# Channel phase: reordering of the early loads on the sync queue, the moment and root steps on Vector and Pool, and the x sums on TensorE

A Trainium2 kernel in raw Bass, reviewed for correctness before it was run.

## The reference

~~~python
import numpy as np
import jax
import jax.numpy as jnp
def _softmax(x, axis=-1):
    return jax.nn.softmax(x, axis=axis)
def _gelu(x):
    return jax.nn.gelu(x, approximate=True)
def _silu(x):
    return jax.nn.silu(x)
def _sigmoid(x):
    return jax.nn.sigmoid(x)
def _layernorm(x, axis=-1, eps=1e-05):
    m = jnp.mean(x, axis=axis, keepdims=True)
    v = jnp.var(x, axis=axis, keepdims=True)
    return (x - m) / jnp.sqrt(v + eps)
def _scatter_add(tgt, idx, src, axis=0):
    return tgt.at[idx].add(src)
def _segment_sum(src, seg, n):
    return jax.ops.segment_sum(src, seg, n)
kernel_name = 'mk_xattn_ffn_d2_seqx_r4_59361c'
def setup_inputs(seed: int=0):
    np.random.seed(seed)
    _w = jnp.asarray
    def _rec_inputs():
        import jax
        import jax.numpy as jnp
        _rk = jax.random.key(seed)
        x = -0.000125 + 0.9999 * jax.random.normal(jax.random.fold_in(_rk, 1), (8, 256, 1024), jnp.float32)
        _lenS = 256 - jax.random.randint(jax.random.fold_in(_rk, 7), (8,), 0, max(1, 256 // 4) + 1, jnp.int32)
        _lenS2 = 256 - jax.random.randint(jax.random.fold_in(_rk, 8), (8,), 0, max(1, 256 // 4) + 1, jnp.int32)
        _ctx_4096P = jax.random.normal(jax.random.fold_in(_rk, 11), (8, 16, 1024), jnp.float32)
        _ctx_4096c = jax.random.dirichlet(jax.random.fold_in(_rk, 511), 0.3 * jnp.ones((16,), jnp.float32), (8, 256))
        _ctx_4096t = jnp.einsum('bsk,bkd->bsd', _ctx_4096c, _ctx_4096P)
        _ctx_4096t = _ctx_4096t * jax.lax.rsqrt(jnp.mean(jnp.square(_ctx_4096t)) + 1e-12) * 0.953939
        ctx_4096 = -1.52775e-05 + 0.999936 * (_ctx_4096t + 0.3 * jax.random.normal(jax.random.fold_in(_rk, 611), (8, 256, 1024), jnp.float32))
        return (x, ctx_4096)
    x, ctx_4096 = _rec_inputs()
    def _L0_xattn_setup():
        import jax, jax.numpy as jnp
        import numpy as np
        import math
        EPS = 1e-05
        LAMBDA = 0.6
        def _crucial_k(C):
            f = math.floor(LAMBDA * C)
            return f + f % 2
        def _conv1d(y, w):
            return jax.lax.conv_general_dilated(y, w, window_strides=(1,), padding=((3, 3),), dimension_numbers=('NCH', 'OIH', 'NCH'))
        def _norm_active(z, gamma, beta):
            mu = jnp.mean(z, axis=(0, 2), keepdims=True)
            var = jnp.mean((z - mu) ** 2, axis=(0, 2), keepdims=True)
            zn = (z - mu) * jax.lax.rsqrt(var + EPS)
            zn = zn * gamma.reshape(1, -1, 1) + beta.reshape(1, -1, 1)
            return jax.nn.sigmoid(jax.nn.relu(zn))
        key = jax.random.key(seed)
        k1, k2, k3 = jax.random.split(key, 3)
        B, C, L = (32, 64, 1024)
        x = jax.random.normal(k1, (B, C, L), dtype=jnp.float32)
        channel_map = jax.random.normal(k2, (B, C, L), dtype=jnp.float32)
        fan_in = 2 * 7
        bound = 1.0 / math.sqrt(fan_in)
        conv_w = jax.random.uniform(k3, (1, 2, 7), jnp.float32, -bound, bound)
        bn_gamma = jnp.ones((1,), jnp.float32)
        bn_beta = jnp.zeros((1,), jnp.float32)
        return {'x': x, 'channel_map': channel_map, 'conv_w': conv_w, 'bn_gamma': bn_gamma, 'bn_beta': bn_beta}
    _L0_xattn_all = _L0_xattn_setup()
    _L0_xattn_in = {k: v for k, v in _L0_xattn_all.items() if k in ('conv_w', 'bn_gamma', 'bn_beta')}
    del _L0_xattn_all
    def _L0_ffn_setup():
        import jax, jax.numpy as jnp
        import numpy as np
        ALPHA = 32
        R = 16
        SCALING = ALPHA / R
        key = jax.random.key(seed)
        k1, k2, k3, k4 = jax.random.split(key, 4)
        B_, S, D = (4, 512, 1024)
        H, r, O = (8, R, 1024)
        x = jax.random.normal(k1, (B_, S, D), dtype=jnp.float32)
        A = jax.random.normal(k2, (H, r, D), dtype=jnp.float32) * 0.02
        Bm = jax.random.normal(k3, (H, O, r), dtype=jnp.float32) * 0.02
        Wr = jax.random.normal(k4, (H, D), dtype=jnp.float32) * 0.02
        br = jnp.zeros((H,), dtype=jnp.float32)
        return {'x': x, 'A': A, 'B': Bm, 'Wr': Wr, 'br': br}
    _L0_ffn_all = _L0_ffn_setup()
    _L0_ffn_in = {k: v for k, v in _L0_ffn_all.items() if k in ('A', 'B', 'Wr', 'br')}
    del _L0_ffn_all
    def _L1_xattn_setup():
        import jax, jax.numpy as jnp
        import numpy as np
        key = jax.random.key(seed)
        k1, k2 = jax.random.split(key)
        B, Lq, Lk, D = (16, 256, 512, 1024)
        query = jax.random.normal(k1, (B, Lq, D), dtype=jnp.float32)
        key_t = jax.random.normal(k2, (B, Lk, D), dtype=jnp.float32)
        return {'query': query, 'key': key_t}
    _L1_xattn_all = _L1_xattn_setup()
    _L1_xattn_in = {k: v for k, v in _L1_xattn_all.items() if k in ()}
    del _L1_xattn_all
    def _L1_ffn_setup():
        import jax, jax.numpy as jnp
        import numpy as np
        D_IN = 1024
        D_OUT = 1024
        RANK = 16
        NUM_EXPERTS = 8
        TOP_K = 2
        SCALING = 32.0 / RANK
        key = jax.random.key(seed)
        ks = jax.random.split(key, 6)
        x = jax.random.normal(ks[0], (4, 512, D_IN), dtype=jnp.float32)
        W_base = jax.random.normal(ks[1], (D_OUT, D_IN), dtype=jnp.float32) * (1.0 / np.sqrt(D_IN))
        b_base = jax.random.normal(ks[2], (D_OUT,), dtype=jnp.float32) * 0.01
        W_router = jax.random.normal(ks[3], (NUM_EXPERTS, D_IN), dtype=jnp.float32) * 0.01
        A_stack = jax.random.uniform(ks[4], (NUM_EXPERTS, RANK, D_IN), dtype=jnp.float32, minval=-1.0, maxval=1.0) * (1.0 / np.sqrt(D_IN))
        B_stack = jax.random.normal(ks[5], (NUM_EXPERTS, D_OUT, RANK), dtype=jnp.float32) * 0.02
        return {'x': x, 'W_base': W_base, 'b_base': b_base, 'W_router': W_router, 'A_stack': A_stack, 'B_stack': B_stack}
    _L1_ffn_all = _L1_ffn_setup()
    _L1_ffn_in = {k: v for k, v in _L1_ffn_all.items() if k in ('W_base', 'b_base', 'W_router', 'A_stack', 'B_stack')}
    del _L1_ffn_all
    return {'x': x, 'ctx_4096': ctx_4096, 'L0_xattn_conv_w': _L0_xattn_in['conv_w'], 'L0_xattn_bn_gamma': _L0_xattn_in['bn_gamma'], 'L0_xattn_bn_beta': _L0_xattn_in['bn_beta'], 'L0_ffn_A': _L0_ffn_in['A'], 'L0_ffn_B': _L0_ffn_in['B'], 'L0_ffn_Wr': _L0_ffn_in['Wr'], 'L0_ffn_br': _L0_ffn_in['br'], 'L1_ffn_W_base': _L1_ffn_in['W_base'], 'L1_ffn_b_base': _L1_ffn_in['b_base'], 'L1_ffn_W_router': _L1_ffn_in['W_router'], 'L1_ffn_A_stack': _L1_ffn_in['A_stack'], 'L1_ffn_B_stack': _L1_ffn_in['B_stack']}
def reference(x, ctx_4096, L0_xattn_conv_w, L0_xattn_bn_gamma, L0_xattn_bn_beta, L0_ffn_A, L0_ffn_B, L0_ffn_Wr, L0_ffn_br, L1_ffn_W_base, L1_ffn_b_base, L1_ffn_W_router, L1_ffn_A_stack, L1_ffn_B_stack):
    import jax
    import jax.numpy as jnp
    def _L0_xattn_ref(x, channel_map, conv_w, bn_gamma, bn_beta):
        import jax, jax.numpy as jnp
        import numpy as np
        import math
        EPS = 1e-05
        LAMBDA = 0.6
        def _crucial_k(C):
            f = math.floor(LAMBDA * C)
            return f + f % 2
        def _conv1d(y, w):
            return jax.lax.conv_general_dilated(y, w, window_strides=(1,), padding=((3, 3),), dimension_numbers=('NCH', 'OIH', 'NCH'))
        def _norm_active(z, gamma, beta):
            mu = jnp.mean(z, axis=(0, 2), keepdims=True)
            var = jnp.mean((z - mu) ** 2, axis=(0, 2), keepdims=True)
            zn = (z - mu) * jax.lax.rsqrt(var + EPS)
            zn = zn * gamma.reshape(1, -1, 1) + beta.reshape(1, -1, 1)
            return jax.nn.sigmoid(jax.nn.relu(zn))
        B, C, L = x.shape
        k = _crucial_k(C)
        cm = jnp.moveaxis(channel_map, 1, 2)
        _, topk_idx = jax.lax.top_k(cm, k)
        b_idx = jnp.arange(B)[:, None, None]
        l_idx = jnp.arange(L)[None, :, None]
        mask = jnp.zeros((B, L, C), x.dtype).at[b_idx, l_idx, topk_idx].set(1.0)
        crucial_channels = jnp.moveaxis(mask, 2, 1)
        subcrucial_channels = 1.0 - crucial_channels
        crucial_features = crucial_channels * x
        subcrucial_features = subcrucial_channels * x
        c_max = jnp.max(crucial_features, axis=1, keepdims=True)
        c_avg = jnp.mean(crucial_features, axis=1, keepdims=True) * (C / k)
        s_max = jnp.max(subcrucial_features, axis=1, keepdims=True)
        s_avg = jnp.mean(subcrucial_features, axis=1, keepdims=True) * (C / (C - k))
        crucial_x = jnp.concatenate([c_max, c_avg], axis=1)
        subcrucial_x = jnp.concatenate([s_max, s_avg], axis=1)
        A_S1 = _norm_active(_conv1d(crucial_x, conv_w), bn_gamma, bn_beta)
        A_S2 = _norm_active(_conv1d(subcrucial_x, conv_w), bn_gamma, bn_beta)
        return crucial_features * A_S1 + subcrucial_features * A_S2
    def _L0_ffn_ref(x, A, B, Wr, br):
        import jax, jax.numpy as jnp
        import numpy as np
        ALPHA = 32
        R = 16
        SCALING = ALPHA / R
        H = A.shape[0]
        router_logits = jnp.einsum('bsd,hd->bsh', x, Wr) + br
        scores = H * jax.nn.softmax(router_logits, axis=-1)
        low = jnp.einsum('bsd,hrd->bshr', x, A)
        out = jnp.einsum('bshr,hor,bsh->bso', low, B, scores)
        return SCALING * out
    def _L1_xattn_ref(query, key):
        import jax, jax.numpy as jnp
        import numpy as np
        a = jnp.einsum('bqd,bkd->bqk', query, key)
        e = jax.nn.softmax(a, axis=-1)
        c = jnp.einsum('bqk,bkd->bqd', e, key)
        return c
    def _L1_ffn_ref(x, W_base, b_base, W_router, A_stack, B_stack):
        import jax, jax.numpy as jnp
        import numpy as np
        D_IN = 1024
        D_OUT = 1024
        RANK = 16
        NUM_EXPERTS = 8
        TOP_K = 2
        SCALING = 32.0 / RANK
        orig_shape = x.shape
        xf = x.reshape(-1, D_IN)
        logits = xf @ W_router.T
        probs = jax.nn.softmax(logits, axis=-1)
        topk_p, topk_i = jax.lax.top_k(probs, TOP_K)
        topk_p = topk_p / jnp.sum(topk_p, axis=-1, keepdims=True)
        combine = jnp.sum(jax.nn.one_hot(topk_i, NUM_EXPERTS, dtype=xf.dtype) * topk_p[..., None], axis=1)
        h = jnp.einsum('nd,erd->ner', xf, A_stack)
        h = h * combine[..., None]
        lora_out = jnp.einsum('ner,eor->no', h, B_stack) * SCALING
        base_out = xf @ W_base.T + b_base
        out = base_out + lora_out
        return out.reshape(orig_shape[:-1] + (D_OUT,))
    x = x + _L0_xattn_ref(_layernorm(x, axis=-1), ctx_4096, L0_xattn_conv_w, L0_xattn_bn_gamma, L0_xattn_bn_beta)
    x = x + _L0_ffn_ref(_layernorm(x, axis=-1), L0_ffn_A, L0_ffn_B, L0_ffn_Wr, L0_ffn_br)
    x = x + _L1_xattn_ref(_layernorm(x, axis=-1), ctx_4096)
    x = x + _L1_ffn_ref(_layernorm(x, axis=-1), L1_ffn_W_base, L1_ffn_b_base, L1_ffn_W_router, L1_ffn_A_stack, L1_ffn_B_stack)
    return x
_drawn_inputs = setup_inputs
def setup_inputs(seed=0):
    import zlib
    import numpy as np
    out = dict(_drawn_inputs(seed))
    spreads = {'L0_ffn_br': (0.0, 0.1)}
    factors = {'L1_ffn_b_base': 8.0}
    for name, (base, spread) in spreads.items():
        noise = np.random.default_rng([zlib.crc32(name.encode()), seed]).standard_normal(out[name].shape)
        drawn = base * np.exp(spread * noise) if base else spread * noise
        out[name] = jnp.asarray(drawn.astype(out[name].dtype))
    for name, factor in factors.items():
        out[name] = (out[name] * factor).astype(out[name].dtype)
    return out
~~~

## The kernel before

This version passed the check below.

Parts that the change does not touch are left out, as marked.

~~~python
from contextlib import ExitStack
import concourse.bass as bass
from concourse import mybir
ALU = mybir.AluOpType
ACT = mybir.ActivationFunctionType
AX_X = mybir.AxisListType.X
F32 = mybir.dt.float32
F16 = mybir.dt.float16
BF16 = mybir.dt.bfloat16
P = 128
B = 8
C = 256
D = 1024
CH = C // P
DC = D // P
NT = B * CH
HALF = 512
TOP = 154
TAPS = 7
H = 8
R = 16
HR = H * R
WA = HR + H
EPS_LN = 1e-5
EPS_BN = 1e-5
WS = 64.0
LORA = 2.0
KS = 1.0 / 256.0
WINDOW = 8
AIM = 149.6
QUANTILE, DENSITY = 0.213, 0.39
NEAR_ENOUGH = 13.0
FOLDS = 4
LINKS_A_ROUND = 70
TAKEN = -3.4028234663852886e38
def rounds(eng, n):
    yield 0
    if n > 1:
        with eng.Fori(1, n) as i:
            yield i
def after(tile):
# ... lines 42 to 45 left out
def build_kernel(nc, x, ctx_in, conv_w, bn_gamma, bn_beta, A0, B0, Wr0, br0, W_base, b_base, Wr1, A1, B1, out):
    stack = ExitStack()
    with stack:
        def sb(name, shape, dt=F32, scope=stack):
            return scope.enter_context(nc.sbuf_tensor(name, shape, dt))
        def ps(name, shape, scope, dt=F32):
            return scope.enter_context(nc.psum_tensor(name, shape, dt))
        def sem(name):
            return stack.enter_context(nc.semaphore(name))
# ... lines 55 to 79 left out
def phase_channels(nc, sb, ps, sem, sems, env):
# ... lines 81 to 85 left out
    with scope:
# ... lines 87 to 162 left out
            d = {"hi": down_hi[i], "lo": down_lo[i]}
            return lambda part, half: d[part][:, 4 * half:4 * half + 4, c0:c1]
        def into_up(i):
            d = {"hi": up_hi[i], "lo": up_lo[i]}
            return lambda part, half: d[part][:, half * HALF:(half + 1) * HALF].rearrange("p (c n) -> p c n", c=4)
        items = []
        for i, (a, w, bm) in enumerate(((env["A0"], env["Wr0"], env["B0"]), (env["A1"], env["Wr1"], env["B1"]))):
            items.append((a.rearrange("h r d -> (h r) d"), HR, P, into_down(i, 0, HR), None))
            items.append((w, H, H, into_down(i, HR, WA), None))
            items.append((bm.rearrange("h (c p) r -> p c h r", p=P), P, P, into_up(i), "up"))
        arrived, per_slot = [], [0, 0]
        for n, item in enumerate(items):
            per_slot[n % 2] += 16 * (DC if item[4] == "up" else 1)
            arrived.append(per_slot[n % 2])
        def steps(eng, step, links=None):
            for b in (0, 1):
                step(0, b, b, True, True)
            if links is not None:
                entry = links["base"] + links["n"]
            with eng.Fori(1, B // 2 - 1) as g:
                if links is not None:
                    links["base"], links["n"] = entry + (g - 1) * LINKS_A_ROUND, 0
                for j in range(2):
                    step(g, j, 2, True, True)
            if links is not None:
                assert links["n"] == LINKS_A_ROUND, links["n"]
                links["base"], links["n"] = entry + (B // 2 - 2) * LINKS_A_ROUND, 0
            step(B // 2 - 1, 0, 2, True, True)
            step(B // 2 - 1, 1, 2, True, False)
            step(B // 2, 0, 2, False, False)
            step(B // 2, 1, 2, False, False)
        def before(g, j):
            return (g, 0) if j == 1 else (g - 1, 1)
        def next_to(g, j):
            return (g, 1) if j == 0 else (g + 1, 0)
        block = scope.enter_context(nc.Block())
        @block.sync
        def _(sp):
            sp.dma_start(taps[:, :], env["conv_w"].rearrange("a c t -> (a c t)").partition_broadcast(P)).then_inc(taps_in, 16)
            sp.dma_start(env["br_bc"][:, :], env["br0"].partition_broadcast(P)).then_inc(small_in, 16)
            sp.dma_start(env["bias_bc"][:, :], env["b_base"].partition_broadcast(P)).then_inc(small_in, 16)
            sp.dma_start(bn[:, 0:1], env["bn_gamma"].partition_broadcast(P)).then_inc(small_in, 16)
            sp.dma_start(bn[:, 1:2], env["bn_beta"].partition_broadcast(P)).then_inc(small_in, 16)
            def load_weights(n):
                src, rows, _, _, kind = items[n]
                s = n % 2
                sp.wait_ge(w_turned[s], n // 2)
                if kind == "up":
                    for c in range(DC):
                        sp.dma_start(w_in[s][:, c * P:(c + 1) * P].rearrange("p (h r) -> p h r", h=H),
                                     src[:, c]).then_inc(w_loaded[s], 16)
                else:
                    sp.dma_start(w_in[s][0:rows, :], src).then_inc(w_loaded[s], 16)
            def load(b, j, first=False):
                for h in range(CH):
                    if not first:
                        sp.wait_ge(c_turned, 4 * b - 4)
                    sp.dma_start(c_in[j][h][:, :], ctx_in[b, h * P:(h + 1) * P, :]).then_inc(c_loaded[j][h], 16)
                for h in range(CH):
                    if not first:
                        sp.wait_ge(x_normed, CH * b - CH)
                    sp.dma_start(x_in[j][h][:, :], x[b, h * P:(h + 1) * P, :]).then_inc(x_loaded[j][h], 16)
            for n in range(2):
                load_weights(n)
            load(1, 1, True)
            for n in range(2, len(items)):
                load_weights(n)
            with sp.Fori(1, B // 2) as g:
                for j in range(2):
                    load(2 * g + j, j)
        @block.scalar
        def _(act):
            for h in range(CH):
                act.dma_start(c_in[0][h][:, :], ctx_in[0, h * P:(h + 1) * P, :]).then_inc(c_loaded[0][h], 16)
                act.dma_start(x_in[0][h][:, :], x[0, h * P:(h + 1) * P, :]).then_inc(x_loaded[0][h], 16)
            def hi_parts(n):
                _, _, cols, dest, _ = items[n]
                s = n % 2
                act.wait_ge(w_turned[s], n // 2 + 1)
                for half in range(2):
                    src = w_ps[:, half * HALF:(half + 1) * HALF].rearrange("p (c n) -> p c n", c=4)[:, :, 0:cols]
                    last = act.activation(dest("hi", half), src, ACT.Copy, scale=WS)
                last.then_inc(w_hi, 1)
            def count(g, j, i, behind=2, here=False):
                act.wait_ge(aimed[j], 5 * g + i + 1)
                for u in range(DC):
                    last = act.activation(compared[j][:, u, :], keys[j][:, u, :], ACT.Sign, bias=lower[j][:, u:u + 1],
                                          accum_out=signs[j][:, u:u + 1])
                last.then_inc(counted[j], 1)
                if behind < 2 and here and 4 * j + i < len(items):
                    hi_parts(4 * j + i)
            def copy_keys(b, j):
                for n in range(4):
                    act.wait_ge(c_turned, 4 * b + n + 1)
                    act.activation(keys[j][:, 2 * n:2 * n + 2, :],
                                   c_ps[:, (n % 2) * HALF:(n % 2 + 1) * HALF].rearrange("p (u c) -> p u c", u=2),
                                   ACT.Copy, scale=KS).then_inc(keys_copied, 1)
            def copy_x(b, j):
                for n in range(4):
                    act.wait_ge(x_turned, 4 * b + n + 1)
                    act.activation(xt[j][:, 2 * n:2 * n + 2, :],
                                   x_ps[:, (n % 2) * HALF:(n % 2 + 1) * HALF].rearrange("p (u c) -> p u c", u=2),
                                   ACT.Copy).then_inc(xt_copied, 1)
            def normalise(b, j):
                act.wait_ge(x_shift, 3 * b + 3)
                act.wait_ge(x_turned, 4 * b)
                for h in range(CH):
                    act.activation(xn[h][:, :], x_in[j][h][:, :], ACT.Identity, bias=shift[:, h:h + 1],
                                   scale=rs[:, h:h + 1]).then_inc(x_normed, 1)
            def step(g, j, behind, here, ahead):
                b = 2 * g + j
                old = behind >= 1 and (here or j == 0)
                if here:
                    act.wait_ge(keys_copied, 4 * b + 4)
                    count(g, j, 0, behind, here)
                if old:
                    count(*before(g, j), 4)
                if here:
                    count(g, j, 1, behind, here)
                    if behind >= 2:
                        act.wait_ge(split, b - 1)
                    copy_x(b, j)
                    count(g, j, 2, behind, here)
                if ahead:
                    normalise(b + 1, (j + 1) % 2)
                if here:
                    count(g, j, 3, behind, here)
                if old:
                    act.wait_ge(proven, b)
                    act.dma_start(mask[:, b - 1, :, :], taken[:, :, :]).then_inc(mask_stored, 16)
                if ahead:
                    copy_keys(b + 1, (j + 1) % 2)
            normalise(0, 0)
            copy_keys(0, 0)
            steps(act, step)
            act.wait_ge(mask_stored, 16 * B)
            act.wait_ge(z_act_in, 1)
            act.activation(coef[:, :, :], zc[:, :, :], ACT.Sigmoid).then_inc(z_act, 1)
        @block.gpsimd
        def _(pool):
            pool.memset(ident[:, :], 0.0).then_inc(const_ready, 1)
            pool.memset(wide[:, :], 0.0).then_inc(const_ready, 1)
            pool.memset(ones[:, :], 1.0).then_inc(const_ready, 1)
            pool.memset(minus_half[:, :], -0.5).then_inc(const_ready, 1)
            pool.memset(half_power[:, :], 0.5).then_inc(const_ready, 1)
            pool.memset(ones16[:, :], 1.0).then_inc(const_ready, 1)
            for k in range(8):
                pool.memset(order[:, :, k:k + 1], k + 1.0).then_inc(const_ready, 1)
            pool.wait_ge(const_ready, 14)
            pool.affine_select(out=ident[:, :], in_=ident[:, :], compare_op=ALU.not_equal, fill=1.0, base=0,
                               pattern=[[-1, P]], channel_multiplier=1).then_inc(const_ready, 1)
            pool.affine_select(out=wide[:, :], in_=wide[:, :], compare_op=ALU.not_equal, fill=1.0,
                               base=131, pattern=[[-1, 384 + TAPS - 1]], channel_multiplier=1).then_inc(const_ready, 1)
            pool.wait_ge(const_ready, 16)
            def square(g, j):
                for h in range(CH):
                    wait_alone(pool, const_ready, (c_loaded[j][h], 16 * g + 16), (moments, 2 * g + j))
                    pool.tensor_tensor(c_sq[h][:, :], c_in[j][h][:, :], c_in[j][h][:, :], ALU.mult).then_inc(squared, 1)
            def root(b, j):
                wait_alone(pool, const_ready, (spread, b + 1))
                pool.tensor_tensor(sd[j][:, :], v1[j][:, :], half_power[:, :], ALU.pow).then_inc(rooted, 1)
            def scale_and_shift(b):
                wait_alone(pool, const_ready, (x_stats, b + 1))
                pool.tensor_scalar(ve[:, :], mv[:, :, 1], EPS_LN, None, ALU.add).then_inc(x_eps, 1)
                wait_alone(pool, const_ready, (x_eps, b + 1), (x_normed, CH * b))
                pool.tensor_tensor(rs[:, :], ve[:, :], minus_half[:, :], ALU.pow).then_inc(x_rstd, 1)
                pool.tensor_scalar(minus_mean[:, :], mv[:, :, 0], -1.0, None, ALU.mult).then_inc(x_rstd, 1)
                wait_alone(pool, const_ready, (x_rstd, 2 * b + 2))
                pool.tensor_tensor(shift[:, :], minus_mean[:, :], rs[:, :], ALU.mult).then_inc(x_shift, 1)
                pool.tensor_copy(rstd_x[:, bass.ts(b, CH)], rs[:, :]).then_inc(x_shift, 1)
                pool.tensor_copy(mean_x[:, bass.ts(b, CH)], mv[:, :, 0]).then_inc(x_shift, 1)
            def gather(b):
                wait_alone(pool, const_ready, (split, b + 1))
                pool.tensor_copy(maps[:, 0, 0, b, 1:1 + DC], largest[:, 0, :]).then_inc(mapped, 1)
                pool.tensor_copy(maps[:, 1, 0, b, 1:1 + DC], largest[:, 1, :]).then_inc(mapped, 1)
                width = C // 2
                for n in range(FOLDS - 1):
                    pool.tensor_tensor(cruc[:, :, 0:width], cruc[:, :, 0:width], cruc[:, :, width:2 * width],
                                       ALU.add).then_inc(folded, 1)
                    width //= 2
                    wait_alone(pool, const_ready, (folded, (FOLDS - 1) * b + n + 1))
                pool.tensor_tensor(part_sums[:, bass.ts(b, DC), :], cruc[:, :, 0:width], cruc[:, :, width:2 * width],
                                   ALU.add).then_inc(mapped, 1)
            def step(g, j, behind, here, ahead):
                b = 2 * g + j
                if ahead:
                    square(*next_to(g, j))
                    scale_and_shift(b + 1)
                    root(b + 1, (j + 1) % 2)
                if behind >= 2:
                    gather(b - 2)
            square(0, 0)
            scale_and_shift(0)
            root(0, 0)
            pool.wait_ge(mapped, 1)
            steps(pool, step)
            pool.wait_ge(z_var, 1)
            pool.tensor_tensor(zr[:, :], zv[:, :], minus_half[:, :], ALU.pow).then_inc(z_rstd, 1)
        @block.tensor
        def _(pe):
            pe.wait_ge(const_ready, 16)
            def turn_weights(n):
                _, rows, cols, _, _ = items[n]
                s = n % 2
                pe.wait_ge(w_loaded[s], arrived[n])
                pe.wait_ge(w_split, n)
                for c in range(DC):
                    last = pe.transpose(w_ps[:, c * P:c * P + cols], w_in[s][0:rows, c * P:(c + 1) * P],
                                        ident[0:rows, 0:rows])
                last.then_inc(w_turned[s], 1)
            def turn(b, n, dst, src, turned, copied, first=False):
                if not (first and n < 2):
                    pe.wait_ge(copied, 4 * b + n - 1)
                for u in range(2):
                    for h in range(CH):
                        at, c = (n % 2) * HALF + u * C + h * P, 2 * n + u
                        last = pe.transpose(dst[:, at:at + P], src[h][:, c * P:(c + 1) * P], ident[:, :])
                last.then_inc(turned, 1)
            def turn_x(b, groups, first=False):
                pe.wait_ge(x_normed, CH * b + CH)
                for n in groups:
                    turn(b, n, x_ps, xn, x_turned, xt_copied, first)
            def turn_keys(g, j, groups, first=False):
                for h in range(CH):
                    pe.wait_ge(c_loaded[j][h], 16 * g + 16)
                for n in groups:
                    turn(2 * g + j, n, c_ps, c_in[j], c_turned, keys_copied, first)
            def sum_keys(b, j, first=False):
                pe.wait_ge(squared, CH * b + CH)
                if not first:
                    pe.wait_ge(spread, b - 1)
                for c in range(DC):
                    for h in range(CH):
                        pe.matmul(mom_ps[j][:, 0, c:c + 1], c_in[j][h][:, c * P:(c + 1) * P], ones[:, 0:1],
                                  start=(h == 0), stop=(h == CH - 1))
                    for h in range(CH):
                        last = pe.matmul(mom_ps[j][:, 1, c:c + 1], c_sq[h][:, c * P:(c + 1) * P], ones16[:, :],
                                         start=(h == 0), stop=(h == CH - 1))
                last.then_inc(moments, 1)
            def sum_x(b):
                for c in range(DC):
                    for h in range(CH):
                        last = pe.matmul(sum_ps[:, bass.ds(DC * b + c, 1)], xn[h][:, c * P:(c + 1) * P], ones[:, 0:1],
                                         start=(h == 0), stop=(h == CH - 1))
                last.then_inc(x_summed, 1)
            def step(g, j, behind, here, ahead):
                b = 2 * g + j
                weights = range(4 * b, min(4 * b + 4, len(items))) if behind < 2 else ()
                for n in weights[0:1]:
                    turn_weights(n)
                if here:
                    turn_x(b, (0, 1), behind == 0)
                for n in weights[1:2]:
                    turn_weights(n)
                if ahead:
                    sum_keys(b + 1, (j + 1) % 2, behind == 0)
                if here:
                    sum_x(b)
                    turn_x(b, (2, 3))
                for n in weights[2:3]:
                    turn_weights(n)
                if ahead:
                    turn_keys(*next_to(g, j), (0, 1))
                for n in weights[3:4]:
                    turn_weights(n)
                if behind >= 1 and (here or j == 0):
                    pe.wait_ge(proof, b)
                    pe.matmul(any_ps[:, :], ones[:, :], n_wrong[:, :], start=True, stop=True).then_inc(proved, 1)
                if ahead:
                    turn_keys(*next_to(g, j), (2, 3))
            sum_keys(0, 0, True)
            turn_keys(0, 0, range(4), True)
            steps(pe, step)
            pe.wait_ge(mapped, 3 * B + 1)
            pe.wait_ge(maps_scaled, 2)
            pe.wait_ge(chain, 2 * TAPS)
            n = 0
            for ch in range(2):
                for shift, at in ((0, 256), (1, 128), (2, 0)):
                    n += 1
                    last = pe.matmul(x_ps[:, 0:2 * B * DC].rearrange("p (k b c) -> p k b c", k=2, b=B),
                                     band[ch][:, at:at + P], maps[:, :, ch, :, shift:shift + DC],
                                     start=(n == 1), stop=(n == 6))
            last.then_inc(z_done, 1)
            for n in range(2):
                pe.wait_ge(z_sums, n + 1)
                pe.matmul(c_ps[:, 2 * n:2 * n + 2], ones[:, :], zs[:, :], start=True, stop=True).then_inc(z_done, 1)
        @block.vector
        def _(dve):
            dve.wait_ge(taps_in, 16)
            dve.wait_ge(const_ready, 16)
            LEAD = 2 * TAPS
            for ch in range(2):
                for t in range(TAPS):
                    w = taps[:, ch * TAPS + t:ch * TAPS + t + 1]
                    if t == 0:
                        ins = dve.tensor_scalar(band[ch][:, :], wide[:, 0:384], w, None, ALU.mult)
                    else:
                        ins = dve.scalar_tensor_tensor(band[ch][:, :], wide[:, t:t + 384], w, band[ch][:, :],
                                                       ALU.mult, ALU.add)
                    ins.then_inc(chain, 1)
                    dve.wait_ge(chain, ch * TAPS + t + 1)
            def lo_parts(n):
                _, _, cols, dest, _ = items[n]
                dve.wait_ge(w_hi, n + 1)
                for half in range(2):
                    src = w_ps[:, half * HALF:(half + 1) * HALF].rearrange("p (c n) -> p c n", c=4)[:, :, 0:cols]
                    last = dve.scalar_tensor_tensor(dest("lo", half), src, WS, dest("hi", half), ALU.mult, ALU.subtract)
                last.then_inc(w_split, 1)
            dve.wait_ge(small_in, 64)
            dve.memset(maps[:, :, :, :, :].rearrange("p a b c d -> p (a b c d)"), 0.0).then_inc(mapped, 1)
            links = {"base": LEAD, "n": 0}
            def link(ins, between=None):
                links["n"] += 1
                own = links["base"] + links["n"]
                ins.then_inc(chain, 1)
                if between is not None:
                    next(between, None)
                wait_alone(dve, const_ready, (chain, own))
            def first_aim(b, j):
                dve.wait_ge(moments, b + 1)
                link(dve.tensor_scalar(m1[j][:, :], mom_ps[j][:, 0, :], KS / C, None, ALU.mult))
                link(dve.tensor_tensor(bend[j][:, :], m1[j][:, :], m1[j][:, :], ALU.mult))
                link(dve.scalar_tensor_tensor(v1[j][:, :], mom_ps[j][:, 1, :], KS * KS / C, bend[j][:, :], ALU.mult,
                                              ALU.subtract))
                dve.tensor_scalar(v1[j][:, :], v1[j][:, :], 0.0, None, ALU.max).then_inc(spread, 1)
            def first_aim_end(b, j):
                dve.wait_ge(rooted, b + 1)
                dve.tensor_scalar(gain[j][:, :], sd[j][:, :], -1.0 / (C * DENSITY), None, ALU.mult)
                dve.scalar_tensor_tensor(lower[j][:, :], sd[j][:, :], QUANTILE, m1[j][:, :], ALU.mult,
                                         ALU.subtract).then_inc(aimed[j], 1)
            def steer_by(g, j, i, between=None):
                dve.wait_ge(counted[j], 5 * g + i + 1)
                link(dve.tensor_scalar(off[j][:, :], signs[j][:, :], 0.5, C / 2.0 - AIM, ALU.mult, ALU.add), between)
# ... lines 497 to 544 left out
                    last = dve.tensor_scalar(taken[:, u, :], keys[j][:, u, :], last_key[:, u:u + 1], None, ALU.is_ge,
                                             ALU.add, accum_out=reached[:, u:u + 1])
                link(last)
                dve.tensor_scalar(wrong[:, :], reached[:, :], float(TOP), None, ALU.not_equal, ALU.add,
                                  accum_out=n_wrong[:, :]).then_inc(proof, 1)
            def settle(b, j):
                dve.wait_ge(proved, b + 1)
                link(dve.tensor_copy(failed[:, :], any_ps[0:1, :]))
                again = dve.value_load(failed[0:1, 0:1], min_val=0, max_val=P * DC)
                n_rounds = (TOP + 7) // 8
                left = TOP - 8 * (n_rounds - 1)
                with dve.If(again > 0):
                    for u in range(DC):
                        dve.max(top8[:, :], keys[j][:, u, :])
                        dve.drain()
                        dve.match_replace(work[:, :], top8[:, :], keys[j][:, u, :], TAKEN)
                        dve.drain()
                        with dve.Fori(0, n_rounds - 2):
                            dve.max(top8[:, :], work[:, :])
                            dve.drain()
                            dve.match_replace(work[:, :], top8[:, :], work[:, :], TAKEN)
                            dve.drain()
                        dve.max(top8[:, :], work[:, :])
                        dve.drain()
                        dve.memset(top8[:, left:8], TAKEN)
                        dve.drain()
                        dve.match_replace(work[:, :], top8[:, :], work[:, :], TAKEN)
                        dve.drain()
                        dve.tensor_tensor(taken[:, u, :], work[:, :], keys[j][:, u, :], ALU.not_equal)
                        dve.drain()
                dve.sem_inc(proven, 1)
            def x_statistics(g, j):
                b = 2 * g + j
                for h in range(CH):
                    dve.wait_ge(x_loaded[j][h], 16 * g + 16)
                    for k in range(2):
                        last = dve.bn_stats(stats[:, h, k, :], x_in[j][h][:, k * HALF:(k + 1) * HALF])
                last.then_inc(x_parts, 1)
                wait_alone(dve, const_ready, (x_parts, b + 1), (x_shift, 3 * b))
                for h in range(CH):
                    last = dve.bn_aggr(mv[:, h, :], stats[:, h, :, :])
                last.then_inc(x_stats, 1)
            def step(g, j, behind, here, ahead):
                b = 2 * g + j
                prev = before(g, j)
                old = behind >= 1 and (here or j == 0)
                if behind >= 2:
                    wait_alone(dve, const_ready, (xt_copied, 4 * b - 4), (mapped, 3 * b - 5))
                if old:
                    steer_by(*prev, 3, crucial(j) if behind >= 2 else None)
                elif behind >= 2:
                    for _ in crucial(j):
                        pass
                weights = range(4 * b, min(4 * b + 3, len(items))) if behind < 2 else ()
                if behind == 1 and 4 * b - 1 < len(items):
                    lo_parts(4 * b - 1)
                if ahead:
                    x_statistics(*next_to(g, j))
                if here:
                    steer_by(g, j, 0, subcrucial(j, DC * (b - 2)) if behind >= 2 else None)
                    for n in weights[0:1]:
                        lo_parts(n)
                elif behind >= 2:
                    for _ in subcrucial(j, DC * (b - 2)):
                        pass
                if ahead:
                    first_aim(b + 1, (j + 1) % 2)
                if old:
                    level_of(*prev)
                    put_away(prev[1])
                if here:
                    steer_by(g, j, 1, nearest() if old else None)
                    for n in weights[1:2]:
                        lo_parts(n)
                elif old:
                    for _ in nearest():
                        pass
                if ahead:
                    first_aim_end(b + 1, (j + 1) % 2)
                if old:
                    prove(b - 1, prev[1])
                if here:
                    steer_by(g, j, 2)
                    for n in weights[2:3]:
                        lo_parts(n)
                if old:
                    settle(b - 1, prev[1])
            x_statistics(0, 0)
            first_aim(0, 0)
            first_aim_end(0, 0)
            steps(dve, step, links)
            t = {"n": 0}
            def then(ins):
                t["n"] += 1
                ins.then_inc(tail, 1)
                dve.wait_ge(tail, t["n"])
            dve.wait_ge(mapped, 3 * B + 1)
            dve.wait_ge(x_summed, B)
            then(dve.tensor_reduce(maps[:, 0, 1, :, 1:1 + DC], part_sums[:, :, :].rearrange("p (b c) n -> p b c n", b=B),
                                   AX_X, ALU.add))
            then(dve.tensor_tensor(maps[:, 1, 1, :, 1:1 + DC], sum_ps[:, 0:B * DC].rearrange("p (b c) -> p b c", b=B),
                                   maps[:, 0, 1, :, 1:1 + DC], ALU.subtract))
            for kind, n in ((0, TOP), (1, C - TOP)):
                v = maps[:, kind, 1, :, :]
                dve.tensor_scalar(v, v, 1.0 / C, float(C / n), ALU.mult, ALU.mult).then_inc(maps_scaled, 1)
            z = x_ps[:, 0:2 * B * DC].rearrange("p (k n) -> p k n", k=2)
            N = float(B * D)
            dve.wait_ge(z_done, 1)
            dve.tensor_reduce(zs[:, :], z, AX_X, ALU.add).then_inc(z_sums, 1)
            dve.wait_ge(z_done, 2)
            then(dve.tensor_scalar(zm[:, :], c_ps[:, 0:2], 1.0 / N, None, ALU.mult))
            for k in range(2):
                then(dve.tensor_scalar(zc[:, k, :], z[:, k, :], zm[:, k:k + 1], None, ALU.subtract))
            then(dve.tensor_tensor(zq[:, :, :], zc[:, :, :], zc[:, :, :], ALU.mult))
            dve.tensor_reduce(zs[:, :], zq[:, :, :], AX_X, ALU.add).then_inc(z_sums, 1)
            dve.wait_ge(z_done, 3)
            dve.tensor_scalar(zv[:, :], c_ps[:, 2:4], 1.0 / N, EPS_BN, ALU.mult, ALU.add).then_inc(z_var, 1)
            dve.wait_ge(z_rstd, 1)
            then(dve.tensor_scalar(zg[:, :], zr[:, :], bn[:, 0:1], None, ALU.mult))
            for k in range(2):
                then(dve.tensor_scalar(zc[:, k, :], zc[:, k, :], zg[:, k:k + 1], bn[:, 1:2], ALU.mult, ALU.add))
            dve.tensor_scalar(zc[:, :, :], zc[:, :, :], 0.0, None, ALU.max).then_inc(z_act_in, 1)
            dve.wait_ge(z_act, 1)
            then(dve.tensor_tensor(dcoef[:, :], coef[:, 0, :], coef[:, 1, :], ALU.subtract))
def phase_apply(nc, sb, ps, sem, sems, env):
    x, mask, mean_x, rstd_x, coef, dcoef, ident, resid = (
        env[k] for k in ("x", "mask", "mean_x", "rstd_x", "coef", "dcoef", "ident", "resid"))
    scope = ExitStack()
    with scope:
        x_in = [sb(f"ax_in{s}", [P, D], F32, scope) for s in range(CH)]
        gate = [sb(f"gate{q}", [P, DC, C], F32, scope) for q in range(2)]
        prod = [sb(f"prod{s}", [P, D], F32, scope) for s in range(CH)]
        bank = [ps(f"abank{i}", [P, 2 * HALF], scope) for i in range(4)]
        x_loaded, gate_ready, added = (sems(n) for n in ("ax_loaded", "gate_ready", "added"))
        turned, multiplied = (sems(n, 4) for n in ("a_turned", "multiplied"))
        block = scope.enter_context(nc.Block())
        @block.sync
        def _(sp):
            for b in rounds(sp, B):
                for h in range(CH):
                    sp.wait_ge(added[h], b)
                    sp.dma_start(x_in[h][:, :], x[b, h * P:(h + 1) * P, :]).then_inc(x_loaded[h], 16)
        @block.scalar
        def _(act):
            for p in rounds(act, B // 2):
                for q in range(2):
                    for h in range(CH):
# ... lines 692 to 732 left out
def product(pe, acc, pairs, first=True, final=True):
    for n, (w, m) in enumerate(pairs):
        last = pe.matmul(acc, w, m, start=(first and n == 0), stop=(final and n == len(pairs) - 1))
    return last
class Norm:
# ... lines 738 to 786 left out
def phase_stream(nc, sb, ps, sem, sems, env):
# ... lines 788 to 793 left out
    with scope:
# ... lines 795 to 829 left out
        L_LINKS, F_LINKS = 3, 9
        def steps(eng, step):
            for n in range(4):
                step(n // 2, n % 2, n)
            with eng.Fori(2, NT // 2 - 1) as g:
                for s in range(2):
                    step(g, s, 2 * g + s)
# ... lines 837 to 849 left out
        @block.sync
        def _(sp):
            def step(g, s, n):
                for place in range(3):
                    for o in base_block(n, place):
                        sp.wait_ge(b_turned, o - 1 if o > 1 else 0)
                        sp.dma_start(b_in[o % 2][:, :], W_base[o * P:(o + 1) * P, :]).then_inc(b_loaded[o % 2], 16)
                if s == 1 and there(n + 1):
                    for h in range(CH):
                        since(sp, (k_turned, 2 * g + h + 1), (v_hi_ready, 2 * g + h + 1), (v_lo_ready, 2 * g + h + 1))
                        sp.dma_start(c_in[h][:, :], ctx_in[g + 1, h * P:(h + 1) * P, :]).then_inc(c_loaded[h], 16)
                if there(n - 3):
                    sp.wait_ge(f_added, 2 * (n - 3) + 2)
                    sp.dma_start(out[n - 3], resid[:, n - 3, :]).then_inc(f_stored, 16)
            for h in range(CH):
                sp.dma_start(c_in[h][:, :], ctx_in[0, h * P:(h + 1) * P, :]).then_inc(c_loaded[h], 16)
            steps(sp, step)
            sp.wait_ge(f_stored, 16 * NT)
        @block.gpsimd
        def _(pool):
# ... lines 870 to 888 left out
        def _(pe):
# ... lines 890 to 911 left out
            def step(g, s, n):
                m, k, fs = n - 1, n - 3, (s + 1) % 2
                L, Q, F = there(n), there(m), there(k)
# ... lines 915 to 981 left out
        def _(act):
# ... lines 983 to 992 left out
            def step(g, s, n):
                m, k, fs = n - 1, n - 3, (s + 1) % 2
                L, Q, F = there(n), there(m), there(k)
# ... lines 996 to 1039 left out
        def _(dve):
# ... lines 1041 to 1118 left out
            def step(g, s, n):
                m, k, fs = n - 1, n - 3, (s + 1) % 2
                L, Q, F = there(n), there(m), there(k)
# ... lines 1122 to 1178 left out
_INS = ["x", "ctx_4096", "L0_xattn_conv_w", "L0_xattn_bn_gamma", "L0_xattn_bn_beta", "L0_ffn_A", "L0_ffn_B",
        "L0_ffn_Wr", "L0_ffn_br", "L1_ffn_W_base", "L1_ffn_b_base", "L1_ffn_W_router", "L1_ffn_A_stack",
        "L1_ffn_B_stack"]
def kernel(**inputs):
    import numpy as _np
    import concourse.bacc as _bacc
    from concourse import mybir as _mybir
    from concourse.bass_utils import run_bass_kernel_spmd as _run
    nc = _bacc.Bacc("TRN2", target_bir_lowering=False, num_devices=1)
    arrays, args = {}, []
    for name in _INS:
        a = _np.ascontiguousarray(inputs[name])
        arrays[f"in_{name}_dram"] = a
        args.append(nc.dram_tensor(f"in_{name}_dram", a.shape, _mybir.dt.from_np(a.dtype), kind="ExternalInput").ap())
    out = nc.dram_tensor("out_0_dram", (B, C, D), F32, kind="ExternalOutput").ap()
# ... lines 1194 to 1197 left out
~~~

## The change

The change shortens waits in the software-pipelined channel phase. The sync queue fetches batch 2 in between the weight loads, so that the first steps do not wait for inputs. Vector takes the first aim for the next batch later in its step, with `prove` placed between its two halves to cover the Pool square root, and Pool runs `gather` ahead of `root`. TensorE moves the x column sums, which only the tail needs, behind the transposes and the proof matmul that other engines wait for.

~~~diff
--- before.py
+++ after.py
@@ -224,11 +224,14 @@
                     sp.dma_start(x_in[j][h][:, :], x[b, h * P:(h + 1) * P, :]).then_inc(x_loaded[j][h], 16)
             for n in range(2):
                 load_weights(n)
             load(1, 1, True)
-            for n in range(2, len(items)):
+            load_weights(2)
+            load(2, 0)
+            for n in range(3, len(items)):
                 load_weights(n)
-            with sp.Fori(1, B // 2) as g:
+            load(3, 1)
+            with sp.Fori(2, B // 2) as g:
                 for j in range(2):
                     load(2 * g + j, j)
         @block.scalar
         def _(act):
@@ -347,11 +350,12 @@
                 b = 2 * g + j
                 if ahead:
                     square(*next_to(g, j))
                     scale_and_shift(b + 1)
-                    root(b + 1, (j + 1) % 2)
                 if behind >= 2:
                     gather(b - 2)
+                if ahead:
+                    root(b + 1, (j + 1) % 2)
             square(0, 0)
             scale_and_shift(0)
             root(0, 0)
             pool.wait_ge(mapped, 1)
@@ -416,9 +420,8 @@
                     turn_weights(n)
                 if ahead:
                     sum_keys(b + 1, (j + 1) % 2, behind == 0)
                 if here:
-                    sum_x(b)
                     turn_x(b, (2, 3))
                 for n in weights[2:3]:
                     turn_weights(n)
                 if ahead:
@@ -427,8 +430,10 @@
                     turn_weights(n)
                 if behind >= 1 and (here or j == 0):
                     pe.wait_ge(proof, b)
                     pe.matmul(any_ps[:, :], ones[:, :], n_wrong[:, :], start=True, stop=True).then_inc(proved, 1)
+                if here:
+                    sum_x(b)
                 if ahead:
                     turn_keys(*next_to(g, j), (2, 3))
             sum_keys(0, 0, True)
             turn_keys(0, 0, range(4), True)
@@ -606,10 +611,8 @@
                         lo_parts(n)
                 elif behind >= 2:
                     for _ in subcrucial(j, DC * (b - 2)):
                         pass
-                if ahead:
-                    first_aim(b + 1, (j + 1) % 2)
                 if old:
                     level_of(*prev)
                     put_away(prev[1])
                 if here:
@@ -619,11 +622,13 @@
                 elif old:
                     for _ in nearest():
                         pass
                 if ahead:
-                    first_aim_end(b + 1, (j + 1) % 2)
+                    first_aim(b + 1, (j + 1) % 2)
                 if old:
                     prove(b - 1, prev[1])
+                if ahead:
+                    first_aim_end(b + 1, (j + 1) % 2)
                 if here:
                     steer_by(g, j, 2)
                     for n in weights[2:3]:
                         lo_parts(n)
~~~

## The check

The check is the build for the chip, then a run in the instruction-level simulator with its race detector on. The run must end, and the outputs must be finite and agree with the reference within bounds. The ways it can end:

A. it passes
B. a data race: two accesses to the same memory (SBUF, PSUM or DRAM) that nothing orders, a PSUM bank conflict among them
C. a semaphore race: a wait that different increments can meet, or an increment or clear that is not ordered with a wait and can change what the wait sees
D. deadlock or hang: instructions wait on each other for ever, whether the build finds the cycle, the simulator stops, or the run times out
E. NaN or inf turns up in an output or on the way
F. wrong values: finite, but they differ from the reference by more than the check allows
G. a read of memory that was never written or still holds another tile's data, or an access out of bounds
H. the build refuses the kernel: no space, an operand or instruction that the hardware rules do not allow, or a check of the builder such as low-precision accumulation
I. the chip stops the program with an error

## The review, before the run

**Sync queue.** `load(2, 0)` now stands after `load_weights(2)`.
- It waits for `c_turned` >= 4, met by the prologue `turn_keys(0, 0, range(4), True)`, and for `x_normed` >= 2, met by `normalise(0, 0)`.
- `sum_keys(0)` precedes those transposes on TensorE and itself waits for `squared`. So c_in[0] has no reader left, and every wait for 16 on `c_loaded[0][h]` has passed.
- x_in[0] was read by `x_statistics(0, 0)`, which leads through `x_stats` and `x_shift` to the normalise. It is free too.
- `load_weights(3)`, `(4)` and `(5)` need weight turns 1, 2 and 3. All three are in TensorE's step 0, which needs only batches 0 and 1.
- `load(3, 1)` waits for `c_turned` >= 8 and `x_normed` >= 4, both from step 0. `Fori(2, B // 2)` covers batches 4 to 7. Each batch is loaded once, and no cycle appears.

**Pool.** `gather(b - 2)` waits for `split` >= b-1, from `subcrucial` early in Vector's step. `root(b + 1)` waits for `spread` >= b+2, from the later `first_aim`. Vector reaches that without `rooted`, and `first_aim_end` comes afterwards. No cycle.

**Vector.** The same links are issued in another order, so the round should still total 70 and the assertion hold.
- m1 and v1 now have to survive only `prove`. Previously they survived `level_of`, `put_away`, steer 1 and `nearest`.
- `first_aim_end` still follows `level_of(*prev)` before it overwrites lower and gain of that parity.
- `prove` previously ran after that overwrite, so it cannot need the old values.
- `sum_keys(b + 1)` waits for `spread` >= b, so mom_ps of that parity has been read.

**TensorE and xn (least trust).** xn has one buffer per half: `xn[h]` carries no batch parity.
- Its writer is ACT's `normalise`. Its readers are TensorE's `turn_x` and `sum_x`.
- The writer's guard is `act.wait_ge(x_shift, 3 * b + 3)` and `act.wait_ge(x_turned, 4 * b)`. `normalise(b + 1)` therefore waits only until the four x transposes of batch b are done.
- Before, `sum_x(b)` stood ahead of `turn_x(b, (2, 3))`. The increment to 4b+4 then also proved that the sums had been read, by TensorE's program order.
- Now `sum_x(b)` comes after that increment, after half the key turns and after the proof matmul. No wait was added, and ACT never waits for `x_summed`.

Other paths that might order the two:
- `x_shift` comes from Vector statistics and Pool arithmetic on x_in, and neither waits for `sum_x(b)`.
- ACT's preceding `count(b, 2)` waits for `aimed` from steer 1. That needs no x sums and precedes `prove` on Vector.
- For b >= 1, `sum_x(b)` sits behind `pe.wait_ge(proof, b)`, which comes later than that steer.
- `x_normed` orders `normalise(b)` before `turn_x(b)`, and says nothing about `normalise(b + 1)`.

Step 0 in numbers: `turn_x(0, (2, 3))` raises `x_turned` to 4. TensorE then reaches `turn_weights(3)`, which needs `w_split` >= 3. That comes from `lo_parts(2)`, which follows ACT's `hi_parts(2)` at the end of `count(0, 0, 2)`. ACT's next work is `normalise(1, 1)`, with `x_turned` already at 4. It writes xn about when, or before, `sum_x(0)` reads it.

The reverse order is not enforced either. `sum_x(0)` precedes the key turns (2, 3), the first to wait for `copy_keys(1)`. The read and the write are thus unordered both ways. The Trainium skill's architecture page says that engines run in parallel and synchronise only through semaphores, so issue order across engines gives no protection.

The values would also be wrong: sum_ps for batch b would mix in batch b+1 and spoil the sub-crucial mean. The race detector should report the xn conflict before any comparison of outputs.

**Other.** Each `sum_x` accumulation pair opens and closes contiguously, so moving it mixes no groups. The final `dve.wait_ge(x_summed, B)` still counts eight. No shape, dtype or allocation changes.

Chances: A 3%, B 91%, C 1%, D 2%, E 0.3%, F 2%, G 0.3%, H 0.3%, I 0.1%.

Forecast: B

## The result

The version failed with a data race.

~~~text
RaceCondition: Single-core race (core 0)
READ(xn0) without proper synchronization with prior op WRITE(xn0) which is Activation instruction #45, but this READ is only synchronized with Activation instructions through #44.
Prior Instruction I-227 : ACT Activation wait:S[x_turned]>=4 out=[dt.float32@xn0_set:[[1024, 128], [1, 1024]]] in=[dt.float32@x_in10_set:[[1024, 128], [1, 1024]], dt.float32@shift_set:[[2, 128], [1, 1]], dt.float32@rs_set:[[2, 128], [1, 1]], 0] func=ActivationFunctionType.Identity  update:S[x_normed]++1
Current Instruction I-1208 :  PE Matmult out=[dt.float32@some_ps_set:[[512, 128], [1, 1]]] in=[dt.float32@ones_set:[[128, 128], [1, 1]], dt.float32@xn0_set:[[1024, 128], [1, 128]]] start_tensor_calc=True stop_tensor_calc=False tile_size=(128, 128) tile_position=(0, 0) 
~~~

## The repair

A later version passed the same check. Against the failing version:

~~~diff
--- before.py
+++ after.py
@@ -263,18 +263,19 @@
             def copy_x(b, j):
                 for n in range(4):
                     act.wait_ge(x_turned, 4 * b + n + 1)
                     act.activation(xt[j][:, 2 * n:2 * n + 2, :],
                                    x_ps[:, (n % 2) * HALF:(n % 2 + 1) * HALF].rearrange("p (u c) -> p u c", u=2),
                                    ACT.Copy).then_inc(xt_copied, 1)
             def normalise(b, j):
                 act.wait_ge(x_shift, 3 * b + 3)
                 act.wait_ge(x_turned, 4 * b)
+                act.wait_ge(x_summed, b)
                 for h in range(CH):
                     act.activation(xn[h][:, :], x_in[j][h][:, :], ACT.Identity, bias=shift[:, h:h + 1],
                                    scale=rs[:, h:h + 1]).then_inc(x_normed, 1)
             def step(g, j, behind, here, ahead):
                 b = 2 * g + j
                 old = behind >= 1 and (here or j == 0)
                 if here:
                     act.wait_ge(keys_copied, 4 * b + 4)
                     count(g, j, 0, behind, here)
@@ -416,29 +417,28 @@
                     turn_weights(n)
                 if here:
                     turn_x(b, (0, 1), behind == 0)
                 for n in weights[1:2]:
                     turn_weights(n)
                 if ahead:
                     sum_keys(b + 1, (j + 1) % 2, behind == 0)
                 if here:
                     turn_x(b, (2, 3))
+                    sum_x(b)
                 for n in weights[2:3]:
                     turn_weights(n)
                 if ahead:
                     turn_keys(*next_to(g, j), (0, 1))
                 for n in weights[3:4]:
                     turn_weights(n)
                 if behind >= 1 and (here or j == 0):
                     pe.wait_ge(proof, b)
                     pe.matmul(any_ps[:, :], ones[:, :], n_wrong[:, :], start=True, stop=True).then_inc(proved, 1)
-                if here:
-                    sum_x(b)
                 if ahead:
                     turn_keys(*next_to(g, j), (2, 3))
             sum_keys(0, 0, True)
             turn_keys(0, 0, range(4), True)
             steps(pe, step)
             pe.wait_ge(mapped, 3 * B + 1)
             pe.wait_ge(maps_scaled, 2)
             pe.wait_ge(chain, 2 * TAPS)
             n = 0
~~~

## Which parts matter

Each of these was run through the same check:

- only the part of the repair at lines 272 to 272 (from `for h in range(CH):`) of the failing version: failed with a data race ("PsumBankConflict: PSUM bank conflict (core 0): DVE READ(some_ps) and the earlier PE WRITE(some_ps) both use PSUM bank 7, partitions 0-31, and nothing orders them: the earlier instruction is PE instruction #245 and engine DVE is only synchronized with PE instructions through #233. Two engines may not access one 2048-byte PSUM bank within the same 32-partition quadrant at the same time, reads included and whether or not their bytes overlap (here partitions 0-127 on PE and 0-0 on DVE): the bank is one single-ported RAM per partition and the hardware does no")
- only the part of the repair at lines 425 to 425 (from `for n in weights[2:3]:`) of the failing version: failed with a data race, as before
- only the part of the repair at lines 434 to 435 (from `if here:`) of the failing version: deadlocked ("DeadlockException: Deadlock detected! / simulate(): machine quiescent with 19 timeline(s) still parked — deadlock: /   core 0 I-1046: parked on SemWait { wait: SyncWait { sync_type: semaphore, id: 149, ant_name: Some("z_var"), wait_mode: sem_ge_imm, wait_value: Some(1), wait_reg: None }, receive_overhead_ns: 35 }")
- the repair without its part at lines 272 to 272 (from `for h in range(CH):`) of the failing version: failed with a data race ("RaceCondition: Single-core race (core 0) / WRITE(xn0) without proper synchronization with prior op READ(xn0) which is PE instruction #225, but this WRITE is only synchronized with PE instructions through #224. / Prior Instruction I-1312 :  PE Matmult out=[dt.float32@some_ps_set+8:[[512, 128], [1, 1]]] in=[dt.float32@ones_set:[[128, 128], [1, 1]], dt.float32@xn0_set:[[1024, 128], [1, 128]]] start_tensor_calc=True stop_tensor_calc=False tile_size=(128, 128) tile_position=(0, 0) ")
- the repair without its part at lines 425 to 425 (from `for n in weights[2:3]:`) of the failing version: deadlocked ("DeadlockException: Deadlock detected! / simulate(): machine quiescent with 36 timeline(s) still parked — deadlock: /   core 0 I-1217: parked on DeviceAcquire { device: Engine { engine: PE, component: WAIT_STAGE }, role: OTHER, parts: DeviceParts { mask: 65535, mode: 0 } }")
- the repair without its part at lines 434 to 435 (from `if here:`) of the failing version: failed with a data race, as before

## Why

**The fault.** `xn[h]` is a single buffer per half, written by ACT's `normalise` and read by TensorE's `turn_x` and `sum_x`. Its write guard was `act.wait_ge(x_shift, 3 * b + 3)` and `act.wait_ge(x_turned, 4 * b)`. Neither waits for `x_summed`, the increment of `sum_x` itself.

In the passing version `sum_x(b)` stood before `turn_x(b, (2, 3))`. By TensorE program order, the last `x_turned` increment therefore also covered the sums. The change moved `sum_x(b)` behind that increment, behind `turn_weights(3)` in step 0, and behind the proof matmul. No wait was added.

**The reported pair.**
- The writer waits for `S[x_turned]>=4` and reads `x_in10`, so it is `normalise(1, 1)`, half 0.
- The reader writes column 0 of `some_ps` from the first 128 columns of `xn0` with start set, so it is the first matmul of `sum_x(0)`.

ACT's order up to that write is:

| Instructions | Count | Ends at |
|---|---|---|
| DMA starts | 4 | 4 |
| `normalise(0)` | 2 | 6 |
| `copy_keys(0)` | 4 | 10 |
| count 0 with `hi_parts(0)` | 10 | 20 |
| count 1 with `hi_parts(1)` | 10 | 30 |
| `copy_x` | 4 | 34 |
| count 2 with `hi_parts(2)` | 10 | 44 |

The next instruction, #45, is the `xn0` write. This assumes that DMA starts are numbered, and the fit supports it. TensorE's knowledge of #44 comes through `w_hi`, `lo_parts(2)` and the `w_split` wait of `turn_weights(3)`. In this run the overwrite came first, so this read for batch 0's sums would have taken batch 1's values.

**A second fault from the same move.** With only the new wait (line 272), the run ends in a conflict on PSUM bank 7. Counting TensorE matmuls and transposes gives 160 through step 0 and 224 through `turn_x(1, (2, 3))`. `turn_keys` then ends at 232, the proof matmul is #233, and `sum_x(1)` is #234 to #249.

Vector's one-partition read fits `any_ps[0:1, :]` in `settle(0)`. It knows only the proof matmul, #233, while #245 lies inside `sum_x(1)`. So `sum_ps` and `any_ps` evidently share a bank, and the move put writes to it after the `proved` increment.

**The repair.**
- Lines 425 and 434–435 move `sum_x(b)` to directly after `turn_x(b, (2, 3))`, ahead of the proof matmul. The wait on `proved` then covers the sums as well, which removes the bank conflict.
- Line 272 adds `act.wait_ge(x_summed, b)`, which orders the next overwrite after the sums.

Both are real orderings and cure the faults. The partial runs show that both are needed:
- Without line 272, the `xn0` write is unordered with PE #225, known only through #224. By the count these are the first matmul of `sum_x(1)` and the last transpose before it.
- With the early call added and the late call kept, the data race remains, with or without the wait: the early call's increment already meets `act.wait_ge(x_summed, b)`, so the late call is still unguarded.
- With no `sum_x` at all the kernel deadlocks. Without the wait, the tail's `dve.wait_ge(x_summed, B)` can never be met. With the wait, the one in ACT's `normalise(1)` cannot be met either.

The sync-queue, Pool and Vector reorderings stay in the passing version, and the explanation of both faults does not need them.

Putting `sum_x(b)` back before `turn_x(b, (2, 3))`, with the rest of the change kept, should also serve (not run). The lines that place `sum_ps` and `any_ps` are left out, so their shared bank rests on the tool message.

## On a chip

Yes: the skill page "Trainium Architecture — The Big Picture" says that engines synchronise only through semaphores, so ACT can overwrite `xn` before the sums read it and the x sums come out wrong. The second fault could do harm too, since "PSUM — Partial Sum Buffer" says that a TensorE write meeting a VectorE read in one bank and quadrant raises `PSUM_COLLISION` and mostly returns wrong data. No chip run is shown.

## The review in hindsight

The review was right, on the right buffer and the right pair of batches. The deciding step was to note that `xn[h]` carries no batch parity, and then to ask what the old place of `sum_x` had proved: the increment of `x_turned` to 4b+4 "also proved that the sums had been read, by TensorE's program order". Its step 0 walk through `turn_weights(3)`, `lo_parts(2)` and `hi_parts(2)` is the path by which the tool arrives at #44 against #45.

One real gap remains. The review closed the PSUM side with "Each `sum_x` accumulation pair opens and closes contiguously, so moving it mixes no groups". That answers for accumulation, not for who else uses the bank. The move also carried the `sum_ps` writes past `.then_inc(proved, 1)`, the only increment that `settle` waits for before reading `any_ps`. The run with the new wait alone shows this second race. The allocation lines are left out, so the shared bank could not have been seen. The question of whether `sum_ps` and `any_ps` share one could still have been left open.

## What to carry to other kernels

When reads move to a later place on their engine, list every increment they pass. Each of those increments may have been the proof, by program order alone, that the reads were done, and the next writer of the buffer then needs some other proof, such as a wait of its own. Do the same for the output of the moved work: a PSUM write that moves past an increment can meet another engine's read in the same bank, even where the two touch different columns. After repairing the reported race, check the move again, since the first report can hide a second.
